# A change to a kernel

A Trainium2 kernel in raw Bass. Each change is traced through the code before it is run; then its result is given, and at the end why.

## The inputs

From the reference program:

~~~python
kernel_name = 'mk_xattn_ffn_d1_seqx_r4_3b9cda'
~~~

The reference program's inputs, by name, type and shape:

~~~text
x: float32 [8, 256, 512]
ctx_2048: float32 [8, 256, 512]
mask_Bx1x2048_fk1: float32 [8, 1, 512]
L0_xattn_Wq: float32 [256, 256]
L0_xattn_bq: float32 [256]
L0_xattn_Wk: float32 [256, 256]
L0_xattn_bk: float32 [256]
L0_xattn_Wv: float32 [256, 256]
L0_xattn_bv: float32 [256]
L0_ffn_router_w: float32 [8, 512]
L0_ffn_shared_gate: float32 [352, 512]
L0_ffn_shared_up: float32 [352, 512]
L0_ffn_shared_down: float32 [512, 352]
L0_ffn_w_gate: float32 [8, 352, 512]
L0_ffn_w_up: float32 [8, 352, 512]
L0_ffn_w_down: float32 [8, 512, 352]
~~~

## The kernel

This version passes the check below. Parts that the changes do not touch are left out, as marked.

~~~python
import concourse.bass as bass
from concourse import mybir
from contextlib import ExitStack
F32 = mybir.dt.float32
BF = mybir.dt.bfloat16
HF = mybir.dt.float16
U32 = mybir.dt.uint32
I32 = mybir.dt.int32
ALU = mybir.AluOpType
ACT = mybir.ActivationFunctionType
AX = mybir.AxisListType
B = 8
# ... lines 13 to 16 left out
NTILE = 39
NP = 20
NX = 53
QP = (0, 1, 0)
KP = (0, 0, 1)
NK = 55
IT = 1 / 8
IW = (128, 128, 96)
class Queue:
    def __init__(self):
        self.items = []
    def at(self, when, emit):
        self.items.append((when, len(self.items), emit))
# ... lines 30 to 39 left out
def xattn_moe(nc, x, ctx, mask, maskc, wqkv, bqk, bv, sg, su, sd, we, out):
# ... lines 41 to 45 left out
    yr = nc.dram_tensor("scr_yr", (2048, T), BF, kind="Internal").ap()
    ys = nc.dram_tensor("scr_ys", (128 * NTILE, T), BF, kind="Internal").ap()
    stack = ExitStack()
    with stack:
# ... lines 50 to 55 left out
        identb = sb("identb", [128, 128], BF)
# ... lines 57 to 62 left out
        BIG = sb("BIG", [128, 8, 4352], BF)
# ... lines 64 to 88 left out
        STG = [big[:, 17792:20672].bitcast(F32), xfl[:, 4096:5504], xfl[:, 5632:7168]]
# ... lines 90 to 94 left out
        MX = sb("MX", [128, 2, 16], F32)
        NMP = sb("NMP", [128, 2, 4, 8], HF)
        NT = sb("NT", [8, 2, T], HF)
        IX = sb("IX", [128, NTILE], U32)
# ... lines 99 to 106 left out
        NMR = sb("NMR", [128, 2, 4], F32)
        iotai = sb("iotai", [128, NTILE], I32)
        iotaf = sb("iotaf", [128, NTILE], F32)
        rev8 = sb("rev8", [128, 8], F32)
        M8 = sb("M8", [128, 16, 2], F32)
        SL = sb("SL", [128, 2, 16], U32)
        ET = sb("ET", [128, NTILE], I32)
        RR1, NMR1 = (TB[:, i:i + 16].rearrange("p (a b) -> p a b", a=4) for i in (2016, 2032))
        ZC, ZI, ZO = TB[:, 2008:2012], TB[:, 2012:2016], TB[:, 2007:2008]
        PS = stack.enter_context(nc.psum_tensor("PS", [128, 8, T], F32))
        AVB = 7
        ef = E[:, :, :, :].rearrange("p a b c -> p (a b c)")
        MK = ef[:, 1536:1568]
        Z = ef[:, 1568:1664].rearrange("p (k t) -> p k t", k=3)
        ZP = ef[:, 1664:1760].bitcast(HF).rearrange("p (r k t) -> p r k t", r=2, k=3)
        yT = [v.rearrange("p (r k t) -> p r k t", r=2, k=4) for v in
              (big[:, 17664:21760].bitcast(HF), big[:, 13312:17408].bitcast(HF),
               E[:, 2, :, :].rearrange("p k t -> p (k t)").bitcast(HF),
               E[:, 3, :, :].rearrange("p k t -> p (k t)").bitcast(HF))]
        def pair16(v):
            return v.bitcast(HF).rearrange("p (r t) -> p r t", r=2)
        TH = WP[:, 2048:3072].rearrange("p (a n) -> p a n", a=2)
        Y = [CT[:, :, :, :].rearrange("p a b n -> p (a b) n"), XN[:, :, :, :].rearrange("p a b n -> p (a b) n")]
        YBF = [v.rearrange("p (a t) -> p a t", a=4) for v in
               (ML[:, 0, 0:2, :].rearrange("p a t -> p (a t)").bitcast(BF), big[:, 21760:23808],
                ML[:, 0, 0:2, :].rearrange("p a t -> p (a t)").bitcast(BF),
                E[:, 0, 0:2, :].rearrange("p a t -> p (a t)").bitcast(BF))]
        HS = WP[:, 0:2048].rearrange("p (r a n) -> p r a n", r=2, a=2)
        HS2 = ML[:, 1, :, :]
        H2 = (3, 0, 1, 2)
        at = [0]
        def table(shape, dt=F32, rows=128):
            n = 1
            for k in shape:
                n *= k
            v = TB[0:rows, at[0]:at[0] + n]
            at[0] += n
            if dt is not F32:
                v = v.bitcast(dt)
            return v if len(shape) == 1 else v.rearrange("p (a b) -> p a b", a=shape[0])
        LG = table([T], rows=8)
        OH = [table([16, 8]), table([16, 8])]
        LE, LX = (TM[:, i:i + 4, :].rearrange("p b t -> p (b t)").rearrange("p (a b) -> p a b", b=8) for i in (0, 4))
        MM, PF, TT, S0, S1, PO = (table([16, 8]) for _ in range(6))
        LT, EQ = PF, TT
        LM, LS, LY = (S1[:, i:i + 2, :].rearrange("p a b -> p (a b)") for i in (0, 2, 4))
        CM = TB[:, at[0] - 512:at[0] - 512 + 8 * NTILE].rearrange("p (a b) -> p a b", b=8)
        NI = table([8], I32)
        TC, I0, I1, BX = (table([8]) for _ in range(4))
        SF = table([2, 16])
        EF = table([NTILE])
        tri, ones = table([128]), table([128])
        assert at[0] <= 2007
        i128 = bvB[:, 0:64].bitcast(HF)
        tok = bvB[:, 64:72].bitcast(HF)
        TI = bvB[:, 80:112].bitcast(U32)
        TF, RF = bvB[:, 112:144], bvB[:, 144:176]
        rv = rev8[:, :].rearrange("p (o a) -> p o a", o=1).broadcast_to([128, 16, 8])
        cf = CT[:, :, :, :].rearrange("p a b n -> p (a b n)").bitcast(BF)
        xf = XN[:, :, :, :].rearrange("p a b n -> p (a b n)").bitcast(BF)
        XS = [cf[:, 1024 * i:1024 * i + 1024].rearrange("p (a n) -> p a n", a=2) for i in range(2)]
        XT = [cf[:, 2048 + 1024 * i:3072 + 1024 * i].rearrange("p (k n) -> p k n", k=4) for i in range(2)]
        YS = [xf[:, 1024 * i:1024 * i + 1024].rearrange("p (a n) -> p a n", a=2) for i in range(2)]
        ORT = xf.bitcast(HF).rearrange("p (s r) -> p s r", s=32)
        OTT = cf[:, 2048:2048 + 32 * NTILE].bitcast(HF).rearrange("p (s t) -> p s t", s=32)
        HT = [xf[:, 2048 + 768 * i:2816 + 768 * i].rearrange("p (k n) -> p k n", k=3) for i in range(2)]
        HE = E[:, 2, 0, 0:384].bitcast(BF).rearrange("p (a n) -> p a n", a=2)
        GB = [E[:, i, :, :].rearrange("p a t -> p (a t)").bitcast(BF)[:, 512 * j:512 * j + 512]
              for i in (0, 3) for j in range(8)]
        def qb(u):
            return (u % 3 - 1) % 3
        s = {n: sem(n) for n in (
            "we", "tr", "M", "rt", "i128", "oh", "yb", "xt", "xte", "g2", "th2", "h2", "d2", "de2", "ga", "hp", "ht", "hte",
            "w1", "w2", "tm", "xd", "fr0", "fr1", "pt0", "pt1",
# ... lines 181 to 187 stand in the diff
        s_pw = [sem(f"pw{i}") for i in range(2)]
        s_ld = [sem(f"ld{i}") for i in range(3)]
        s_nl = [sem(f"nl{i}") for i in range(2)]
        s_u = [sem(f"u{i}") for i in range(2)]
        s_ua = [sem(f"ua{i}") for i in range(2)]
        s_ys = [sem(f"ys{i}") for i in range(2)]
        s_yr = [sem(f"yr{i}") for i in range(2)]
        s_xs = [sem(f"xs{i}") for i in range(2)]
        s_g = [sem(f"gth{i}") for i in range(16)]
        pe, act, dve, pool, sp = (Queue() for _ in range(5))
        dch, pch = Chain(s["dch"]), Chain(s["pch"])
        ring, mring = [], []
        for g in range(NG):
            for st in range(4):
                for jj in range(2):
                    ring.append((g / 2 + (st + .5 * jj) * IT, ("x", g, st, jj)))
                    for a in range(2):
                        mring.append((g / 2 - 1 + (st + .1 + .5 * jj + .01 * a) * IT, ("s", g, st, jj, a)))
            ring.append((g / 2 - 1 + 5.75 * IT, ("n", g)))
        for w in range(NU):
            ring += [(w - 3 + 3.75 * IT, ("q", w, 0)), (w - 3 + 4.75 * IT, ("q", w, 1)),
                     (w - 3 + 6.75 * IT, ("k", w, 0)), (w - 3 + 7.75 * IT, ("k", w, 1))]
            tv = -1 - .25 * IT if w == 1 else w - 2 + .75 * IT
            mring += [(tv, ("v", w, 0)), (tv + (.1 if w == 1 else 2) * IT, ("v", w, 1))]
        mring.append((-3 + 3.6 * IT, ("w",)))
        mring.append((-1.26, ("z",)))
        for b in range(B):
            mring.append((2 * b - 3 + 3.7 * IT if b == 0 else 2 * b - 4 + 5.8 * IT, ("f", b)))
        ring.sort()
        mring.sort()
        zi = {name: i for i, (_, name) in enumerate(ring)}
        yi = {name: i for i, (_, name) in enumerate(mring)}
        when_at = {name: t for t, name in ring + mring}
        NRING, NMX = len(ring), len(mring)
        def slot(name):
            return 3 + 2 * (zi[name] % 2)
        def take_slot(e, name):
            if zi[name] >= 2:
                e.wait_ge(s["rc"], zi[name] - 1)
        def take_bank(e, name):
            if yi[name] >= 3:
                e.wait_ge(s["mc"], yi[name] - 2)
        def load_x(b):
            def emit(e):
                if b >= 4:
                    e.wait_ge(s["sw"], 3)
                e.dma_start(X[:, 2 * b:2 * b + 2, :], x[b].rearrange("(o p) t -> p o t", p=128)).then_inc(s_x[b], 16)
            return emit
        def load_source(e, b):
            e.dma_start(CT[:, b % 2, :, :], ctx[b].rearrange("(o p) t -> p o t", p=128)).then_inc(s_ct[b % 2], 16)
        def load_mask(e, b):
            e.dma_start(MB[:, b % 2, :], mask[b:b + 1, :].broadcast_to([128, T])).then_inc(s_mb[b % 2], 16)
        def load_one(e):
            load_x(1)(e)
            load_source(e, 1)
            load_mask(e, 1)
        def sp_setup(e):
            load_x(0)(e)
            e.dma_start(WQ[:, 0, :, :], wqkv[:, 0]).then_inc(s["w"], 16)
            e.dma_start(bqkc[:, :], bqk).then_inc(s["w"], 16)
            load_source(e, 0)
            e.dma_start(WQ[:, 1, :, :], wqkv[:, 1]).then_inc(s["w1"], 16)
            e.dma_start(MK[:, :], mask.rearrange("b (c t) -> (b c) t", t=32)).then_inc(s["msk"], 16)
            load_mask(e, 0)
            e.dma_start(WQ[:, 2, :, :], wqkv[:, 2]).then_inc(s["w2"], 16)
            e.dma_start(bvB[:, :], bv.broadcast_to([128, 256])).then_inc(s["cst"], 16)
            e.dma_start(smc[:, :], maskc).then_inc(s["cst"], 16)
        def load_tm(e):
            m8 = mask.rearrange("b (c t) -> b c t", t=32)
            for b in range(B):
                e.dma_start(TM[:, b, :], m8[b:b + 1].broadcast_to([8, 16, 32])).then_inc(s["tm"], 16)
        sp.at(0.3, load_tm)
        for b in range(2, B):
            sp.at(2 * b - 6 + .02, load_x(b))
# ... lines 262 to 267 left out
        def pool_setup(e):
# ... lines 269 to 281 left out
            e.memset(identb[:, :], 0.0).then_inc(s["id"], 1)
            e.wait_ge(s["id"], 5)
            e.affine_select(out=identb[:, :], in_=identb[:, :], compare_op=ALU.not_equal, fill=1.0, base=0,
                            pattern=[[-1, 128]], channel_multiplier=1).then_inc(s["id"], 1)
            e.iota(iotai[:, :], [[1, NTILE]], base=0, channel_multiplier=0).then_inc(s["id"], 1)
# ... lines 287 to 311 left out
        def dve_aux(e):
# ... lines 313 to 317 left out
            dch.step(e, e.tensor_scalar(Z[:, 2, :], MK[:, :], -1.0, 32000.0, ALU.add, ALU.mult))
            dch.step(e, e.tensor_copy(ZP[:, 0, :, :], Z[:, :, :]))
            e.tensor_tensor(ZP[:, 1, :, :], Z[:, :, :], ZP[:, 0, :, :], ALU.subtract).then_inc(s["ax"], 1)
        dve.at(-10.8, dve_aux)
        def norm(n, tA, tP, tN):
            k = 2 if n < 8 else 4
            x0 = 2 * n if n < 8 else 4 * (n - 8)
            def first_three(e):
                e.wait_ge(s["a"], 4 * (n - 7) - 1)
                e.wait_ge(s["lnB"], n)
                for i in range(3):
                    dch.step(e, e.bn_stats(ST6[:, i, :], X[:, x0 + i, :]))
            def stage_a(e):
# ... lines 331 to 336 left out
                for i in range(3 if n == 11 else 0, k):
                    dch.step(e, e.bn_stats(ST6[:, i, :], X[:, x0 + i, :]))
# ... lines 339 to 341 left out
            def stage_p(e):
# ... lines 343 to 347 left out
                pch.step(e, e.tensor_scalar(v, MV[:, 0:k, 1], 1e-5, None, ALU.add))
                pch.step(e, e.tensor_tensor(r, v, mhalf[:, 0:k], ALU.pow))
                pch.step(e, e.tensor_tensor(t, r, r, ALU.mult))
                pch.step(e, e.tensor_tensor(t, t, v, ALU.mult))
                pch.step(e, e.tensor_scalar(t, t, -0.5, 1.5, ALU.mult, ALU.add))
                pch.step(e, e.tensor_tensor(rr, r, t, ALU.mult))
                pch.step(e, e.tensor_tensor(t, MV[:, 0:k, 0], rr, ALU.mult))
# ... lines 355 to 357 left out
            def normalise(e):
# ... lines 359 to 363 left out
                else:
                    if n >= 10:
                        e.wait_ge(s["gu"], tuse[n - 10] + 1)
                        e.wait_ge(s["yb"], n - 9)
                    elif n == 8:
# ... lines 369 to 382 left out
            def other_half(e):
                e.wait_ge(s["lnB"], n + 1)
                e.wait_ge(s["gu"], tuse[1] + 1)
# ... lines 386 to 390 left out
            if n == 11:
                dve.at(tA - 2.9 * dt_, first_three)
                dve.at(tN - .13 * dt_, other_half)
# ... lines 394 to 397 left out
        def weight_norms():
            name = ("w",)
            bank = yi[name] % 3
# ... lines 401 to 406 left out
            def mm(e):
                e.wait_ge(s["sw2"], 1)
                e.wait_ge(s["oo"], 1)
                for i in range(2):
                    for o in range(2):
                        for kt in range(2):
                            ins = e.matmul(PS[:, bank, 2 * i + o:2 * i + o + 1], SQW[:, i, kt, 128 * o:128 * o + 128],
# ... lines 414 to 416 left out
            def fetch(e):
                e.wait_ge(s["mp"], yi[name] + 1)
                dch.step(e, e.tensor_copy(NQK, PS[:, bank, 0:4]))
# ... lines 420 to 422 left out
            def base_q(e):
                e.wait_ge(s["mc"], yi[name] + 1)
                pch.step(e, e.tensor_scalar(BB, BB, 512.0, None, ALU.mult))
                pch.step(e, e.tensor_tensor(IQ, NQK[:, 0:2], BB[:, 0:2], ALU.add))
                pch.step(e, e.tensor_scalar(IQ, IQ, 1e-30, None, ALU.max))
                pch.step(e, e.tensor_tensor(IQ, IQ, PW[:, 0:2], ALU.pow))
                pch.step(e, e.tensor_scalar(IQ, IQ, 8.0, None, ALU.mult))
            pool.at(when_at[name] + .3 * IT, base_q)
        def balance(b):
            name = ("f", b)
            bank = yi[name] % 3
# ... lines 434 to 443 left out
            def mm(e):
                take_bank(e, name)
                e.wait_ge(s["sqa"], b + 1)
                for kt in range(2):
                    ins = e.matmul(PS[:, bank, 0:1], OO, SQA[:, b % 2, kt:kt + 1], start=(kt == 0), stop=(kt == 1))
                ins.then_inc(s["mp"], 1)
            pe.at(when_at[name], mm)
            def fetch(e):
# ... lines 452 to 454 left out
                e.tensor_tensor(KN, NQK[:, 2:4], PS[:, bank, 0:1].broadcast_to([128, 2]), ALU.mult)\
                    .then_inc(s["mc"], 1)
            dve.at(when_at[name] + DA, fetch)
            def ratio(e):
# ... lines 459 to 461 left out
                pch.step(e, e.tensor_tensor(KN, KN, BB[:, 2:4], ALU.add))
                pch.step(e, e.tensor_scalar(KN, KN, 1e-30, None, ALU.max))
                pch.step(e, e.tensor_tensor(KN, KN, PW[:, 2:4], ALU.pow))
# ... lines 465 to 470 left out
            def columns(e):
                e.wait_ge(s["krr"], b + 1)
                e.tensor_tensor(bq, bqkc[:, 0:2], r8, ALU.mult)
                pch.step(e, e.tensor_scalar(sk, sk, 256.0, None, ALU.mult))
                e.tensor_tensor(bk, bqkc[:, 2:4], sk, ALU.mult).then_inc(s["bal"], 1)
            pool.at(when_at[name] + .32 * IT, columns)
        def split_shared():
            name = ("z",)
            bank = yi[name] % 3
            sizes = (1440, 1408, 1536)
            outs = [swh[:, 0:2880], swh[:, 2880:5696], swh[:, 5696:8768]]
            rows = [v.rearrange("p (k i) -> p k i", k=4) for v in (STG[0], outs[0][:, 0:1440])]
            full = [(STG[0], outs[0][:, 0:1440])] + [(STG[m], outs[m][:, 0:sizes[m]]) for m in (1, 2)]
            cells = [(rows[0][:, :, 0:352], rows[1][:, :, 0:352], 352 * 512, 64.0),
                     (rows[0][:, :, 352:360], rows[1][:, :, 352:360], 8 * 512, 64.0),
# ... lines 486 to 496 left out
            def mm(e):
                take_bank(e, name)
                e.wait_ge(s["zq"], 1)
                e.matmul(PS[:, bank, 0:4], OO, ZS, start=True, stop=True).then_inc(s["mp"], 1)
            pe.at(when_at[name], mm)
            def fetch(e):
                e.wait_ge(s["mp"], yi[name] + 1)
                for i, (_, _, count, _) in enumerate(cells):
                    ins = e.tensor_scalar(ZC[:, i:i + 1], PS[:, bank, i:i + 1], 1 / count, 1e-30, ALU.mult, ALU.max)
                ins.then_inc(s["mc"], 1)
            dve.at(when_at[name] + DA, fetch)
            def factor(e):
                e.wait_ge(s["mc"], yi[name] + 1)
                pch.step(e, e.tensor_tensor(ZC, ZC, mhalf[:, :], ALU.pow))
# ... lines 511 to 514 left out
            def upper(e):
# ... lines 516 to 520 left out
                for v, o in full:
                    e.activation(o, v, ACT.Copy).then_inc(s["zh"], 1)
# ... lines 523 to 531 left out
            def invert(e):
                e.wait_ge(s["zf"], 1)
                dch.step(e, e.reciprocal(ZI, ZC))
                dch.step(e, e.tensor_tensor(ZO, ZI[:, 2:3], ZI[:, 3:4], ALU.mult))
                dch.step(e, e.tensor_scalar(ZO, ZO, 0.5, None, ALU.mult))
# ... lines 537 to 569 left out
        def split_part(w, i):
            b = w // 2
            name = ("qk"[i], w, 1)
            chain = pch if w else dch
# ... lines 574 to 611 left out
        def project_v(w):
            b, half = w // 2, w % 2
            def part(j):
                name = ("v", w, j)
                st = 2 * half + j
                bank = yi[name] % 3
                def mm(e):
# ... lines 619 to 623 left out
                    for kt in range(2):
                        ins = e.matmul(PS[:, bank, 0:256], CT[:, b % 2, kt, 128 * st:128 * st + 128],
# ... lines 626 to 628 left out
                def evac(e):
# ... lines 630 to 634 left out
                    e.tensor_tensor(VT[:, b % 2, st, :, 0:16], PS[:, bank, 0:256].rearrange("p (h d) -> p h d", d=16),
# ... lines 636 to 654 left out
        def scores_max(g):
            u, j0 = g // 2, 2 * (g % 2)
            for tt in range(4):
                for jj in range(2):
                    for a in range(2):
                        name = ("s", g, tt, jj, a)
                        def mm(e, tt=tt, jj=jj, a=a, name=name):
# ... lines 662 to 664 left out
                            rows = slice(64 * a, 64 * a + NX)
                            e.matmul(PS[:, yi[name] % 3, :], QK[rows, qb(u), 0, j0 + jj, 128 * tt:128 * tt + 128],
                                     QK[rows, qb(u), 1, j0 + jj, :], start=True, stop=True).then_inc(s["mp"], 1)
# ... lines 668 to 675 left out
            def split(e):
# ... lines 677 to 679 left out
                top = MX[:, g % 2, :].rearrange("p (t a j) -> p t a j", t=4, a=2)
                p = NMP[:, g % 2, :, :].rearrange("p t (a q j) -> p t a q j", a=2, q=2)
                dch.step(e, e.tensor_scalar(p[:, :, :, 0, :], top, -1 / 32768, None, ALU.mult))
                e.scalar_tensor_tensor(p[:, :, :, 1, :], top, -1 / 32768, p[:, :, :, 0, :], ALU.mult, ALU.subtract)\
# ... lines 684 to 696 left out
            def evac(e):
# ... lines 698 to 700 left out
                e.activation(NT[:, g % 2, :], turned[:, 0:T], ACT.Copy).then_inc(s["rc"], 1)
# ... lines 702 to 709 left out
        def attend(g):
            u, j0, b = g // 2, 2 * (g % 2), g // 4
            t0 = g / 2
            for st in range(4):
                for jj in range(2):
                    name = ("x", g, st, jj)
                    def mm(e, st=st, jj=jj, name=name):
# ... lines 717 to 719 left out
                        for a in range(2):
                            rows = slice(64 * a, 64 * a + NK)
                            ins = e.matmul(PS[:, slot(name) + a, :],
                                           QK[rows, qb(u), 1, j0 + jj, 128 * st:128 * st + 128],
                                           QK[rows, qb(u), 0, j0 + jj, :], start=True, stop=True)
                        ins.then_inc(s["rp"], 1)
                    pe.at(when_at[name], mm)
                    def ex(e, st=st, jj=jj, name=name):
# ... lines 728 to 730 left out
                        elif st == 0 and jj == 0:
# ... lines 732 to 752 left out
            def evac(e):
# ... lines 754 to 756 left out
                e.activation(U[:, g % 2, :], PS[:, AVB, :], ACT.Copy).then_inc(s["ave"], 1)
# ... lines 758 to 762 left out
        def finish_unit(u):
# ... lines 764 to 778 left out
            def recip(e):
# ... lines 780 to 784 left out
                dch.step(e, e.reciprocal(RC[:, :], SM[:, :]))
# ... lines 786 to 798 left out
            def add(e):
# ... lines 800 to 802 left out
                pch.step(e, e.tensor_tensor(RB[:, :], A[:, u % 2, :], RB[:, :], ALU.mult))
# ... lines 804 to 829 left out
        seq = [("G", 0, 2), ("G", 1, 2), ("R", 0), ("T", 2, 0), ("T", 2, 1), ("G", 0, 0), ("R", 1), ("G", 2, 2),
               ("T", 3, 0), ("T", 3, 1), ("R", 2), ("G", 0, 1), ("G", 3, 2), ("R", 3), ("G", 1, 0), ("C",),
               ("G", 1, 1), ("G", 2, 0), ("G", 2, 1), ("G", 3, 0), ("I",), ("G", 3, 1)]
# ... lines 833 to 836 left out
        before = {q: max([p for p in guq[:i] if pair_of[p] == pair_of[q]], key=lambda p: gi[p], default=None)
                  for q, i in gi.items()}
        tq = {q: i for i, q in enumerate([q for q in guq if q[0] == "T"])}
        hq = {q: i for i, q in enumerate([q for q in guq if q[0] == "G"])}
# ... lines 841 to 845 left out
        base, dt_ = 17.0, 1 / 32
        tb = base + len(seq) * dt_ + 2
        def when(item):
            if item in early:
                return 15.15 + .22 * early.index(item)
            if item in last:
                return tb + NP + 2.1 + last.index(item) * 2.5
            if item == ("R", 3):
                return base + (seq.index(item) + 1.2) * dt_
            if item == ("C",):
                return base + (seq.index(item) + 1.5) * dt_
            return base + seq.index(item) * dt_
        def wait_pair(e, q):
# ... lines 859 to 862 left out
            elif pair_of[q] == 4 and p is None:
                e.wait_ge(s["rc"], NRING)
            elif p is None:
                e.wait_ge(s["mc"], NMX)
            elif p[0] == "T":
                e.wait_ge(s["te"], tq[p] + 1)
            else:
                e.wait_ge(s["hm"], hq[p] + 1)
        def wait_bank(e, q):
            if q == ("R", 0):
                e.wait_ge(s["rc"], NRING)
            elif q[0] == "C":
                e.wait_ge(s["ave"], NG)
            elif q[0] == "I":
                e.wait_ge(s["de"], copied)
            elif q[0] == "D" and dq[q] - ndq >= 4:
                e.wait_ge(s["de"], listed + dq[q] - ndq - 3)
        def bc(ap, n=16):
            return ap.rearrange("p (a o) -> p a o", o=1).broadcast_to([128, n, 8])
        def turn_block(blk, j):
            item = ("T", blk, j)
            pair = pair_of[item]
            def mm(e):
# ... lines 886 to 893 left out
                ins.then_inc(s["gu"], 1)
            pe.at(when(item), mm)
            hi, lo = (yT[blk][:, r, 2 * j:2 * j + 2, :] for r in range(2))
            src = PS[:, pair:pair + 2, :]
            def evac(e):
                e.wait_ge(s["gu"], gi[item] + 1)
# ... lines 900 to 906 left out
                else:
                    if j == 0:
                        e.wait_ge(s["av"], 4 * NG)
                    e.activation(hi, src, ACT.Copy).then_inc(s["y16"], 1)
            (dve if blk < 2 else act).at(when(item) + (.4 * IT if blk < 2 else .5 * dt_), evac)
            def rest(e):
                e.wait_ge(s["y16"], tq[item] + 1)
                e.tensor_tensor(lo, src, hi, ALU.subtract).then_inc(s["te"], 1)
            dve.at(when(item) + (.4 * IT if blk < 2 else .6 * dt_), rest)
        def shared_gate_up(blk, it):
            item = ("G", blk, it)
            pair = pair_of[item]
            w = IW[it]
            def mm(c, k):
                def f(e):
                    if c == 0 and k == 0:
                        wait_pair(e, item)
                        e.wait_ge(s["te"], 2 * (blk + 1))
# ... lines 925 to 931 left out
                    if c == 1 and k == 3:
                        ins.then_inc(s["gu"], 1)
                return f
            for c in range(2):
                for k in range(4):
                    pe.at(when(item) + (4 * c + k) * dt_ / 10, mm(c, k))
            def tanh(e):
                e.wait_ge(s["gu"], gi[item] + 1)
                if blk == 0:
                    e.wait_ge(s["zi"], 1)
                if it == 2:
                    if blk:
                        e.wait_ge(s["dn"], dq["R", blk - 1] + 1)
                    e.activation(LG, PS[96:104, pair, :], ACT.Identity, scale=ZI[96:104, 1:2]).then_inc(s["lg"], 1)
# ... lines 946 to 950 left out
                e.activation(TH[0:w, hq[item] % 2, :], PS[0:w, pair, :], ACT.Tanh, scale=ZI[0:w, 0:1]).then_inc(s["th"], 1)
            act.at(when(item) + .5 * dt_, tanh)
            if it == 2:
                dst = pair16(HS2[0:w, H2[blk], :])
            elif blk >= 2:
# ... lines 956 to 959 left out
            def hidden(e):
                e.wait_ge(s["th"], hq[item] + 1)
                e.scalar_tensor_tensor(full, full, 1.0, PS[0:w, pair + 1, :], ALU.add, ALU.mult).then_inc(s["hm"], 1)
            dve.at(when(item) + .7 * dt_, hidden)
            def upper(e):
# ... lines 965 to 971 left out
                elif blk >= 2:
# ... lines 973 to 977 left out
                e.activation(dst[:, 0, :], full, ACT.Copy).then_inc(s["hi"], 1)
            act.at(when(item) + .8 * dt_, upper)
# ... lines 980 to 982 left out
            pool.at(when(item) + .92 * dt_, lower)
        def router(blk):
            item = ("R", blk)
            bank = bank_of[item]
            def mm(e):
                e.wait_ge(s["lg"], blk + 1)
                wait_bank(e, item)
                for nt in range(4):
                    c = 32 * blk + 8 * nt
                    ins = e.transpose(PS[:, bank, c:c + 8], LG[:, 128 * nt:128 * nt + 128], ident[0:8, 0:8])
                ins.then_inc(s["dn"], 1)
            pe.at(when(item), mm)
        def choose():
            item = ("R", 3)
            bank = bank_of[item]
            def top2(e):
                e.wait_ge(s["dn"], dq[item] + 1)
                e.tensor_copy(LT, PS[:, bank, 0:128].rearrange("p (a b) -> p a b", a=16)).then_inc(s["de"], 1)
                e.wait_ge(s["de"], copied)
                dch.step(e, e.tensor_reduce(LM, LT, AX.X, ALU.max))
                e.tensor_tensor(LE, LT, bc(LM), ALU.subtract).then_inc(s["le"], 1)
                e.wait_ge(s["le"], 1)
                for c in range(2):
                    if c:
                        dch.step(e, e.scalar_tensor_tensor(LT, OH[0], -1e30, LE, ALU.mult, ALU.add))
                        dch.step(e, e.tensor_reduce(LS, LT, AX.X, ALU.max))
                        dch.step(e, e.tensor_tensor(EQ, LT, bc(LS), ALU.is_equal))
                    else:
                        dch.step(e, e.tensor_scalar(EQ, LE, 0.0, None, ALU.is_equal))
                    dch.step(e, e.tensor_tensor(EQ, EQ, rv, ALU.mult))
                    dch.step(e, e.tensor_reduce(LM, EQ, AX.X, ALU.max))
                    dch.step(e, e.tensor_tensor(OH[c], rv, bc(LM), ALU.is_equal))
                e.tensor_tensor(MM, OH[0], OH[1], ALU.add).then_inc(s["M"], 1)
                e.tensor_copy(M8[:, :, 1], LS).then_inc(s["top"], 1)
            dve.at(when(item) + .1 * dt_, top2)
            def ex(e):
                e.wait_ge(s["top"], 1)
                e.activation(M8[:, :, 1], M8[:, :, 1], ACT.Exp)
                e.activation(LX, LE, ACT.Exp).then_inc(s["rx"], 1)
            act.at(when(("G", 2, 0)) + .6 * dt_, ex)
            def weights(e):
                e.wait_ge(s["rx"], 1)
                dch.step(e, e.tensor_reduce(LY, LX, AX.X, ALU.add))
                dch.step(e, e.reciprocal(M8[:, :, 0], LY))
                e.tensor_tensor(M8[:, :, 1], M8[:, :, 1], M8[:, :, 0], ALU.mult).then_inc(s["top"], 1)
            dve.at(when(("G", 2, 0)) + .8 * dt_, weights)
        def route():
            item = ("C",)
            r = dq[item]
            bank = bank_of[item]
            def mm(e):
# ... lines 1034 to 1037 left out
                e.matmul(PS[:, bank, 0:128], tri, m, start=True, stop=True)
                e.matmul(PS[:, bank, 128:256], ones, m, start=True, stop=True).then_inc(s["dn"], 1)
            pe.at(when(item), mm)
            def slots(e):
                st = dch.step
                e.wait_ge(s["dn"], r + 1)
                e.tensor_copy(PF, PS[:, bank, 0:128].rearrange("p (a b) -> p a b", a=16))
                e.tensor_copy(TT, PS[:, bank, 128:256].rearrange("p (a b) -> p a b", a=16)).then_inc(s["de"], 1)
                e.wait_ge(s["de"], counted)
# ... lines 1047 to 1073 left out
            dve.at(when(item) + .1 * dt_, slots)
            runs = []
            def owners(e):
                inc = runs[0]
                dch.step(e, e.tensor_tensor(CM, bc(iotaf[:, :], NTILE),
                                            inc.rearrange("p (o a) -> p o a", o=1).broadcast_to([128, NTILE, 8]),
                                            ALU.is_ge))
                dch.step(e, e.tensor_reduce(EF, CM, AX.X, ALU.add))
                e.tensor_scalar(ET[:, :], EF, 7.0, 4352.0, ALU.min, ALU.mult).then_inc(s["rt"], 1)
            dve.at(when(("G", 2, 0)) + .79 * dt_, owners)
            def one_hots(e):
                st = dch.step
                sf = SF.rearrange("p a b -> p (a b)")
                e.wait_ge(s["i128"], 6)
                e.wait_ge(s["gu"], tuse[3] + 1)
# ... lines 1089 to 1094 left out
                st(e, e.tensor_tensor(OTT, TF.rearrange("p (s o) -> p s o", o=1).broadcast_to([128, 32, NTILE]),
                                      iotaf[:, :].rearrange("p (o t) -> p o t", o=1).broadcast_to([128, 32, NTILE]),
                                      ALU.is_equal))
                for c in range(2):
                    o = OTT[:, 16 * c:16 * c + 16, :]
                    ins = e.tensor_tensor(o, o, tok.rearrange("p (s o) -> p s o", o=1).broadcast_to([128, 16, NTILE]),
                                          ALU.mult)
                ins.then_inc(s["oh"], 1)
            dve.at(when(("G", 2, 0)) + .75 * dt_, one_hots)
        def invert_slots():
            item = ("I",)
            r = dq[item]
            bank = bank_of[item]
            def mm(e):
                e.wait_ge(s["oh"], 1)
                wait_bank(e, item)
                for k in range(32):
                    ins = e.matmul(PS[:, bank, 0:NTILE], ORT[:, k, :], OTT[:, k, :], start=(k == 0), stop=(k == 31))
                ins.then_inc(s["dn"], 1)
            pe.at(when(item), mm)
            def evac(e):
                e.wait_ge(s["dn"], r + 1)
                e.tensor_copy(IX[:, :], PS[:, bank, 0:NTILE]).then_inc(s["de"], 1)
            dve.at(when(item) + .1 * dt_, evac)
# ... lines 1119 to 1135 left out
        def shared_down(blk, nt):
            item = ("D", blk, nt)
            r = dq[item]
            bank = bank_of[item]
            def mm(e):
                if nt == 0:
                    e.wait_ge(s["h"], hq["G", blk, 1] + 1)
                    e.wait_ge(s["h"], hq["G", blk, 0] + 1)
                if item == last[0]:
                    e.wait_ge(s["de2"], NTILE)
                    e.wait_ge(s["xte"], NP)
                    e.wait_ge(s["hte"], NTILE)
                wait_bank(e, item)
                n = slice(128 * nt, 128 * nt + 128)
                for it in range(3):
                    h = pair16(HS2[0:96, H2[blk], :] if it == 2 else
                               HS[:, blk, it, :] if blk < 2 else E[:, 1, 2 * (blk - 2) + it, :])
                    for a, c in ((0, 0), (0, 1), (1, 0)):
                        ins = e.matmul(PS[:, bank, :], h[:, a, n], sdw[0:IW[it], c, it, :],
                                       start=(it == a == c == 0), stop=(it == 2 and a == 1))
                ins.then_inc(s["dn"], 1)
            pe.at(when(item), mm)
            def evac(e):
                e.wait_ge(s["dn"], r + 1)
                e.wait_ge(s["ba"], 4 * blk + nt + 1)
                acc = X[:, 4 * blk + nt, :]
                e.scalar_tensor_tensor(acc, PS[:, bank, :], ZO, acc, ALU.mult, ALU.add).then_inc(s["de"], 1)
            dve.at(tb + NP + 3.0 + 2 + 1.95 * last.index(item), evac)
        def add_base(blk, nt):
            def f(e):
# ... lines 1166 to 1169 left out
                e.activation(x, x, ACT.Identity, bias=NMR1[:, blk, nt:nt + 1], scale=RR1[:, blk, nt:nt + 1])\
                    .then_inc(s["ba"], 1)
            return f
        def narrow(blk):
            def f(e):
                e.wait_ge(s["xn"], 8 + blk + 1)
                if blk == 3:
                    e.wait_ge(s["xd"], 1)
                if blk == 0:
                    e.wait_ge(s["pt0"], NU)
                    e.wait_ge(s["pt1"], NU)
                elif blk == 2:
                    e.wait_ge(s_yr[0], 16)
                elif blk == 3:
                    e.wait_ge(s["av"], 4 * NG)
                e.tensor_copy(YBF[blk], Y[blk % 2]).then_inc(s["yb"], 1)
            return f
        def store_rows(blk):
            def f(e):
                e.wait_ge(s["yb"], blk + 1)
                e.dma_start(yr[512 * blk:512 * blk + 512].rearrange("(a p) t -> p a t", p=128), YBF[blk])\
                    .then_inc(s_yr[blk % 2], 16)
            return f
        for q in early + seq + last:
            if q[0] == "T":
                turn_block(q[1], q[2])
            elif q[0] == "G":
                shared_gate_up(q[1], q[2])
            elif q[0] == "R":
                router(q[1])
            elif q[0] == "I":
                invert_slots()
            elif q[0] == "D":
                shared_down(q[1], q[2])
            else:
                choose()
                route()
        norm(8, 14.02, 14.05, 14.35)
        norm(9, 14.40, 14.42, 14.70)
        norm(10, 14.80, 14.85, 15.72)
        norm(11, when(("T", 2, 1)) + .65 * dt_, when(("G", 1, 2)) + .9 * dt_, when(("G", 0, 0)) + .85 * dt_)
        rows_at = (15.06, 15.4, when(("T", 2, 1)) + .9 * dt_, when(("T", 3, 1)) + .9 * dt_)
        for blk in range(4):
            pool.at(rows_at[blk], narrow(blk))
            sp.at(max(rows_at[blk], 16.9), store_rows(blk))
        for i in range(16):
            act.at(tb + 1 + i + .52, add_base(i // 4, i % 4))
        def early_expert(i):
            def f(e):
                if i <= 2:
                    e.wait_ge(s["rp"], zi["x", 31 if i else 29, 3, 1] + 1)
                if i == 7:
                    e.wait_ge(s["fr0"], NU)
                    e.wait_ge(s["fr1"], NU)
                if i == 3:
                    e.wait_ge(s["rc"], zi["k", 15, 1] + 1)
                    e.wait_ge(s["gu"], max(gi[q] for q in gi if q[1] == 1) + 1)
                if i == 4:
                    e.wait_ge(s["gu"], max(gi[q] for q in gi if q[1] == 0) + 1)
                if i == 5:
                    e.wait_ge(s_yr[1], 16)
                if i >= 5:
                    e.wait_ge(s["av"], 4 * NG)
                load_expert(i)(e)
            return f
        pool.at(15.3, early_expert(0))
        for n, i in enumerate((1, 2, 7, 6, 5)):
            pool.at(16.95 + n / 1000, early_expert(i))
        pool.at(when(("G", 3, 2)) + .3 * dt_, early_expert(4))
        pool.at(when(("G", 2, 0)) + .3 * dt_, early_expert(3))
        expert, regs = {}, []
        def gather_slots(j):
            def f(e):
                if j == 0:
                    e.wait_ge(s["de"], listed)
                    e.wait_ge(s_yr[0], 32)
                    e.wait_ge(s_yr[1], 32)
                if j >= 2:
                    e.wait_ge(s["xt"], j - 1)
# ... lines 1249 to 1265 stand in the diff
                                          XS[j % 2][:, a, 128 * k:128 * k + 128], identb[:, :])
# ... lines 1267 to 1276 stand in the diff
            def mm(e):
                if q == 0:
                    e.wait_ge(s["we"], 16 * NE)
                if q < 2:
# ... lines 1281 to 1288 stand in the diff
                expert[q] = e.snap(regs[q % 8], min_val=0, max_val=7 * 4352)
                for c in range(2):
                    for k in range(4):
                        ins = e.matmul(PS[:, 2 * a + c, 0:352], XT[j % 2][:, k, 128 * a:128 * a + 128],
                                       big[:, bass.ds(expert[q] + (1408 * c + 352 * k), 352)],
                                       start=(k == 0), stop=(k == 3))
                ins.then_inc(s["g2"], 1)
            pe.at(tb + j + .4 * a, mm)
            def tanh(e):
                e.wait_ge(s["g2"], q + 1)
                if q >= 2:
                    e.wait_ge(s["h2"], q - 1)
                else:
                    e.wait_ge(s["h"], len(hq) - 1 + q)
                e.activation(TH[:, a, 0:352], PS[:, 2 * a, 0:352], ACT.Tanh, scale=0.5).then_inc(s["th2"], 1)
            act.at(tb + j + .4 * a + .25, tanh)
            def hidden(e):
                if q == 0:
                    e.wait_ge(s["gu"], len(gi))
                    e.memset(HE[:, :, 352:384], 0.0).then_inc(s["hp"], 1)
                e.wait_ge(s["th2"], q + 1)
                if q >= 2:
                    e.wait_ge(s["ht"], q - 1)
                e.scalar_tensor_tensor(HE[:, a, 0:352], TH[:, a, 0:352], 1.0, PS[:, 2 * a + 1, 0:352],
                                       ALU.add, ALU.mult).then_inc(s["h2"], 1)
            dve.at(tb + j + .4 * a + .35, hidden)
        def turn_hidden(j, a):
            q = 2 * j + a
            bank = PS[:, 7, :].bitcast(BF)[:, 0:768].rearrange("p (k a n) -> p k a n", k=3, a=2)
            def mm(e):
                if q == 0:
                    e.wait_ge(s["hp"], 1)
                    e.wait_ge(s["de"], listed)
                else:
                    e.wait_ge(s["hte"], q)
                e.wait_ge(s["h2"], q + 1)
                for k in range(3):
                    ins = e.transpose(bank[:, k, a, :], HE[:, a, 128 * k:128 * k + 128], identb[:, :])
                ins.then_inc(s["ht"], 1)
            pe.at(tb + j + (.9 if a == 0 else 1.1), mm)
            def evac(e):
                e.wait_ge(s["ht"], q + 1)
                if q == 0:
                    e.wait_ge(s["yb"], 4)
                    e.wait_ge(s["gu"], tuse[3] + 1)
                if q >= 4:
                    e.wait_ge(s["d2"], q - 3)
                e.activation(HT[j % 2][:, :, 128 * a:128 * a + 128], bank[:, :, a, :], ACT.Copy)\
                    .then_inc(s["hte"], 1)
            act.at(tb + j + (.98 if a == 0 else 1.18), evac)
        def down(j, a):
            r = 2 * j + a
            def mm(e):
                e.wait_ge(s["hte"], r + 1)
                if r >= 2:
                    e.wait_ge(s["de2"], r - 1)
                for it in range(3):
                    ins = e.matmul(PS[:, 4 + a, :], HT[j % 2][:, it, 128 * a:128 * a + 128],
                                   big[:, bass.ds(expert[r] + (2816 + 512 * it), 512)],
                                   start=(it == 0), stop=(it == 2))
                ins.then_inc(s["d2"], 1)
            pe.at(tb + j + 1 + (.2 if a == 0 else .65), mm)
            def evac(e):
                e.wait_ge(s["d2"], r + 1)
                if r == 0:
                    e.wait_ge(s["yb"], 4)
                    e.wait_ge(s["gu"], tuse[3] + 1)
                if j >= 2 and a == 0:
                    e.wait_ge(s_ys[j % 2], 16 * (j // 2))
                e.tensor_scalar(YS[j % 2][:, a, :], PS[:, 4 + a, :], 0.5, None, ALU.mult).then_inc(s["de2"], 1)
            dve.at(tb + j + 1 + (.38 if a == 0 else .82), evac)
            if a == 1 or r == NTILE - 1:
                def store(e):
                    e.wait_ge(s["de2"], r + 1)
                    e.dma_start(ys[256 * j:128 * r + 128].rearrange("(a p) t -> p a t", p=128), YS[j % 2][:, 0:a + 1, :])\
                        .then_inc(s_ys[j % 2], 16)
                sp.at(tb + j + 1.9, store)
        def first_experts(e):
# ... lines 1367 to 1373 stand in the diff
            for a in range(min(2, NTILE - 2 * j)):
                gate_up(j, a)
                turn_hidden(j, a)
                down(j, a)
        te = tb + NP + 3.0
        def landed(n):
            return te + 3.2 + 1.25 * n
        def gather(i, c):
            n = 2 * i + c
            def f(e):
                if n == 0:
# ... lines 1385 to 1392 stand in the diff
            def add(e):
                e.wait_ge(s_g[n % 16], 16 * (n // 16 + 1))
                if c == 0:
                    e.wait_ge(s["de"], listed + i + 1)
                if c:
                    e.wait_ge(s["ga"], n)
                e.scalar_tensor_tensor(X[:, i, :], GB[n % 16], M8[:, i, c:c + 1], X[:, i, :],
                                       ALU.mult, ALU.add).then_inc(s["ga"], 1)
            dve.at(landed(n), add)
            if c:
                def store(e):
                    e.wait_ge(s["ga"], n + 1)
                    e.dma_start(out[i // 2, 128 * (i % 2):128 * (i % 2) + 128, :], X[:, i, :]).then_inc(s["out"], 16)
                sp.at(te + n + .7, store)
        for i in range(16):
            for c in range(2):
                gather(i, c)
        sp.at(1000, lambda e: e.wait_ge(s["out"], 16 * 16))
        block = stack.enter_context(nc.Block())
        @block.sync
        def _(eng):
            sp.run(eng)
        @block.tensor
        def _(eng):
            pe.run(eng)
        @block.scalar
        def _(eng):
            act.run(eng)
        @block.vector
        def _(eng):
            dve.run(eng)
        @block.gpsimd
        def _(eng):
            pool.run(eng)
def kernel(**inputs):
    import numpy as np
    import concourse.bacc as bacc
    from concourse.bass_utils import run_bass_kernel_spmd as run
    a = {k: np.asarray(v) for k, v in inputs.items()}
    c = np.ascontiguousarray
    p = "L0_xattn_"
    f = "L0_ffn_"
    def rows(w):
        return c(w.T.reshape(-1, 128, w.shape[0]).transpose(1, 0, 2))
    def down(w):
        t = np.zeros((384, w.shape[0]), w.dtype)
        t[:352] = w.T
        return t.reshape(3, 128, w.shape[0]).transpose(1, 0, 2).reshape(128, -1)
    mask = a["mask_Bx1x2048_fk1"].reshape(8, 512)
    arrays = {
        "x": c(a["x"]),
        "ctx": c(a["ctx_2048"]),
        "mask": c(mask),
        "maskc": c(mask.reshape(32, 128).T),
        "wqkv": c(np.stack([rows(a[p + n]) for n in ("Wq", "Wk", "Wv")], axis=1)),
        "bqk": c(np.concatenate([a[p + "bq"].reshape(2, 128).T, a[p + "bk"].reshape(2, 128).T], axis=1)),
        "bv": c(a[p + "bv"].reshape(1, 256)),
        "sg": c(rows(np.concatenate([a[f + "shared_gate"], a[f + "router_w"]], axis=0)).reshape(128, -1)),
        "su": c(rows(a[f + "shared_up"]).reshape(128, -1)),
        "sd": c(down(a[f + "shared_down"])),
        "we": c(np.stack([np.concatenate([rows(g).reshape(128, -1), rows(u).reshape(128, -1), down(d)], axis=1)
                          for g, u, d in zip(a[f + "w_gate"], a[f + "w_up"], a[f + "w_down"])])),
    }
    nc = bacc.Bacc("TRN2", target_bir_lowering=False, num_devices=1)
    args = {n: nc.dram_tensor(f"in_{n}", v.shape, mybir.dt.from_np(v.dtype), kind="ExternalInput").ap()
            for n, v in arrays.items()}
    out = nc.dram_tensor("out_0", (8, 256, 512), F32, kind="ExternalOutput").ap()
    xattn_moe(nc, out=out, **args)
    r = run(nc, [{f"in_{n}": v for n, v in arrays.items()}], core_ids=[0])
    return r.results[0]["out_0"]
~~~

## The check

Each version is built for the chip and then run in the instruction-level simulator with its race detector on. The run must end, and the outputs must be finite and agree with the reference within bounds. A version can fail by a data race, a semaphore race, a deadlock, NaN or inf, wrong values, a read of memory that it has not written, or a refusal by the build. The simulator fills memory that was never written with NaN and refuses most reads of bytes that still belong to an earlier tile.

## Change 1, to the kernel above

~~~diff
--- before.py
+++ after.py
@@ -181,7 +181,7 @@
             "w", "sw", "msk", "ax", "axw", "id", "vt1", "cst", "nm", "av",
             "rp", "rc", "mp", "mc", "oo", "sw2", "sqa", "sg", "zq", "zf", "zt", "zh", "zi", "hm", "hi", "y16", "krd", "krr", "bal",
             "ave", "vs", "sr", "rr", "rw", "rb", "a", "lnA", "lnB", "xn",
-            "dch", "pch", "gu", "te", "th", "h", "lg", "dn", "de", "ba", "y", "le", "rx", "top", "out")}
+            "dch", "pch", "gu", "te", "th", "h", "lg", "dn", "de", "ba", "y", "le", "rx", "top", "xt0", "xte0", "xsa", "out")}
         s_x = [sem(f"x{i}") for i in range(B)]
         s_ct = [sem(f"ct{i}") for i in range(2)]
         s_mb = [sem(f"mb{i}") for i in range(2)]
@@ -1249,17 +1249,24 @@
                 for a in range(min(2, NTILE - 2 * j)):
                     q = 2 * j + a
                     e.indirect_dma_start(XS[j % 2][:, a, :], None, yr,
-                                         bass.IndirectOffsetOnAxis(ap=IX[:, q:q + 1], axis=0)).then_inc(s_xs[j % 2], 16)
+                                         bass.IndirectOffsetOnAxis(ap=IX[:, q:q + 1], axis=0))\
+                        .then_inc(s_xs[j % 2] if q else s["xsa"], 16)
             pool.at(tb + j - 1.5 if j > 1 else when(("G", 3, 0)) + (.9 + .005 * j) * dt_, f)
         def turn_slots(j):
             bank = PS[:, 6, :].bitcast(BF)
             def mm(e):
-                e.wait_ge(s_xs[j % 2], 32 * (j // 2) + 16 * min(2, NTILE - 2 * j))
                 if j == 0:
                     e.wait_ge(s["de"], listed)
                     e.wait_ge(s["id"], 6)
-                else:
-                    e.wait_ge(s["xte"], j)
+                    for a in range(2):
+                        e.wait_ge(s_xs[0] if a else s["xsa"], 16)
+                        for k in range(4):
+                            ins = e.transpose(bank[:, 256 * k + 128 * a:256 * k + 128 * a + 128],
+                                              XS[0][:, a, 128 * k:128 * k + 128], identb[:, :])
+                        ins.then_inc(s["xt"] if a else s["xt0"], 1)
+                    return
+                e.wait_ge(s_xs[j % 2], 32 * (j // 2) + 16 * min(2, NTILE - 2 * j) - (0 if j % 2 else 16))
+                e.wait_ge(s["xte"], j)
                 for k in range(4):
                     for a in range(2):
                         ins = e.transpose(bank[:, 256 * k + 128 * a:256 * k + 128 * a + 128],
@@ -1267,10 +1274,17 @@
                 ins.then_inc(s["xt"], 1)
             pe.at(tb + j - .65, mm)
             def evac(e):
+                rows = bank.rearrange("p (k n) -> p k n", k=4)
+                if j == 0:
+                    e.wait_ge(s["xt0"], 1)
+                    e.activation(XT[0][:, :, 0:128], rows[:, :, 0:128], ACT.Copy).then_inc(s["xte0"], 1)
+                    e.wait_ge(s["xt"], 1)
+                    e.activation(XT[0][:, :, 128:256], rows[:, :, 128:256], ACT.Copy).then_inc(s["xte"], 1)
+                    return
                 e.wait_ge(s["xt"], j + 1)
                 if j >= 2:
                     e.wait_ge(s["g2"], 2 * (j - 1))
-                e.activation(XT[j % 2], bank.rearrange("p (k n) -> p k n", k=4), ACT.Copy).then_inc(s["xte"], 1)
+                e.activation(XT[j % 2], rows, ACT.Copy).then_inc(s["xte"], 1)
             act.at(tb + j - .5 if j else when(("G", 3, 1)) + .6 * dt_, evac)
         def gate_up(j, a):
             q = 2 * j + a
@@ -1281,8 +1295,13 @@
                     e.wait_ge(s["hm"], max(hq[p] for p in hq if pair_of[p] == 2 * q) + 1)
                 if q >= 2:
                     e.wait_ge(s["h2"], q - 1)
+                if q == 0:
+                    e.wait_ge(s["xte0"], 1)
+                elif q == 1:
+                    e.wait_ge(s["xte"], 1)
                 if a == 0:
-                    e.wait_ge(s["xte"], j + 1)
+                    if j:
+                        e.wait_ge(s["xte"], j + 1)
                     if j and j % 4 == 0:
                         n = min(8, NTILE - q)
                         e.reg_load(regs[0:n], ET[0:1, q:q + n])
@@ -1367,7 +1386,7 @@
             e.wait_ge(s["rt"], 1)
             regs.extend(e.alloc_register(f"expert{i}") for i in range(8))
             e.reg_load(regs, ET[0:1, 0:8])
-        pe.at(when(("G", 3, 1)) - .01 * dt_, first_experts)
+        pe.at(when(("G", 3, 1)) + .55 * dt_, first_experts)
         for j in range(NP):
             gather_slots(j)
             turn_slots(j)
@@ -1385,8 +1404,10 @@
                     e.wait_ge(s_ys[0], 8 * NP)
                     e.wait_ge(s_ys[1], 8 * NP)
                     e.wait_ge(s["h"], len(hq))
+                if n >= 16:
+                    e.wait_ge(s["ga"], n - 15)
                 if n and n % 8 == 0:
-                    e.wait_ge(s["ga"], n)
+                    e.wait_ge(s_g[(n - 1) % 16], 16 * ((n - 1) // 16 + 1))
                 e.indirect_dma_start(GB[n % 16], None, ys,
                                      bass.IndirectOffsetOnAxis(ap=SL[:, c, i:i + 1], axis=0)).then_inc(s_g[n % 16], 16)
             pool.at(te + n, f)
~~~

### Trace

1. Hunks in order:
   - `s` gains "xt0", "xte0", "xsa".
   - The gather for q=0 now increments `xsa`. q=1 still increments `s_xs[0]`.
   - `turn_slots(0)` on PE transposes in two halves, a=0 and a=1, both into PSUM bank 6, signalling `xt0` and then `xt`. For j≥1 the `s_xs` threshold is 16 lower when j is even.
   - The j=0 evacuation on ACT becomes two activations, signalling `xte0` and then `xte`.
   - `gate_up` waits on `xte0` for q=0, on `xte` ≥ 1 for q=1, and on `xte` ≥ j+1 for j≥1.
   - `first_experts` moves from -.01 to +.55 dt_ of ("G",3,1).
   - The final gathers wait on `ga` ≥ n-15 from n=16. At n=8, 16, 24 they wait on the previous gather's semaphore instead of `ga` ≥ n.

2. Names. The printed lists hold `xs0`, `xs1`, `xt`, `xte` and `x0`..`x7`, and none equals a new name. Three more semaphores is small growth.

3. Gather counts.
   - `xsa` gets 16, once.
   - `s_xs[0]` gets 16 from q=1, then 32 for each of j=2,4,…,18.
   - j=2 waits on 32·1+32-16 = 48 = 16+32.
   - j=18 waits on 288+32-16 = 304 = 16+9·32.
   - Odd j=1 waits on 32, which q=2 and q=3 give.
   - j=19 waits on 288+16·1 = 304, and nine pairs plus one single tile give 304.
   
   Each wait equals the complete sum of what has been issued, so no partial DMA count can meet it.

4. Could gather j=2 increment `s_xs[0]` before PE's wait for 16 at a=1? It needs `xt` ≥ 1 (`e.wait_ge(s["xt"], j - 1)`). That increment rides on the a=1 transposes, which follow that wait. The same wait covers reuse of XS[0]: PE matmul-type instructions complete in program order, so the a=0 half has been read as well.

5. PE at j=0 waits on `de` ≥ listed and `id` ≥ 6, then on `xsa` ≥ 16. It writes columns 256k..256k+127 (bf16) of bank 6 and increments `xt0`. It then waits on `s_xs[0]` ≥ 16 and writes columns 256k+128..256k+255 of the same bank 6. The view is 1024 bf16 = 2048 bytes, exactly one bank, on all 128 partitions.

6. ACT at j=0 does `e.wait_ge(s["xt0"], 1)` and then reads `rows[:, :, 0:128]`, which are columns 256k..256k+127 of bank 6. Do those bytes overlap the a=1 write? No, they are disjoint. Does anything order the two accesses? Between the `xt0` increment and the a=1 transposes PE waits only on `s_xs[0]`, a DMA completion. It never waits on `xte0` there. ACT's first read waits only on `xt0`. So the ACT read and the PE writes are unordered, in the same bank and all four quadrants.

7. Is that harmful? The Trainium skill's PSUM page says any two of TensorE, ScalarE and VectorE on one bank × quadrant at once raise `PSUM_COLLISION`, at disjoint columns too, and that colliding reads return wrong data. Its rule is to guard by bank, not by address. The old code met it: all eight transposes came first, then `xt`, then one ACT read, and j≥1 waited on `xte` ≥ j.

8. Can the accesses meet in time? The ACT read covers 512 elements per partition: about 186+0.83·512 ≈ 610 ns. If gather q=1 has landed by the time the a=0 transposes end, PE starts a=1 at once and lies inside the read. If it lands over 0.6 µs later, they miss each other. The two gathers are issued back to back on Pool, so either is possible, and no semaphore forbids the overlap.

9. Does nearby code keep a bank discipline? `turn_hidden` puts a=0 and a=1 in different columns of bank 7, and q waits on `hte` ≥ q, so ACT has finished before PE writes the other half. `gate_up` uses banks 2a and 2a+1 and waits on `h2` ≥ q-1. In `turn_block`, DVE's `rest` waits on `y16` after the read. The new split is the exception among the printed lines.

10. XT[0]. For q=0 `gate_up` reads columns 0:128, written before `xte0`. For q=1 it reads 128:256, written before `xte`=1. ACT's second write lies in SBUF columns that q=0 does not read. XT overlaps OTT, which `invert_slots` reads; both new evacuations follow transposes issued after PE's `de` ≥ listed wait, so OTT is dead. XT[0] is rewritten at j=2 after `g2` ≥ 2. `xte` still rises once per j, so `turn_slots(1)`'s `xte` ≥ 1 waits for both halves.

11. Deadlock. The ACT evacuation sits at ("G",3,1)+.6, before `upper` at +.8, as before. PE's j=0 turn at tb-.65 precedes `gate_up`'s `hm` wait at tb. It needs gathers, `de` and `id`, none of which needs that ACT entry in the printed lines. `first_experts` now falls between mm(1,1) at .5 and mm(1,2) at .6; its `rt` comes from DVE's `owners`, placed at ("G",2,0). `expert[0]` is snapped only at tb, later. No cycle is found.

12. Final gathers. GB[n%16] at n=16 needs add 0, and `ga` ≥ 1 gives it. n=31 needs add 15, and `ga` ≥ 16 gives it. Throttle waits: n=8 on `s_g[7]` ≥ 16, n=16 on `s_g[15]` ≥ 16, n=24 on `s_g[7]` ≥ 32. Gather 23 is issued after the n=8 wait in Pool order, so thresholds are unambiguous. Gathers 8..15 lose `ga` ≥ 8. Their E[3] buffers held yT[3], whose PE reads precede the expert stores waited for at n=0. The printed `s_ys` and `h` waits remain.

13. Weighing: counts, XT reuse and GB reuse close. The finding left is bank 6, written by PE for a=1 while ACT may read the a=0 half, with only `xt0` and a DMA semaphore around them. It is met before any value reaches an output. The forecast is a data race of the PSUM bank kind. What doubt remains is that the bytes are disjoint and the overlap depends on gather timing.

Verdict before the run: it fails with a data race (chance of passing: 34 in 100).

### Result

The version failed with a data race.

~~~text
PsumBankConflict: PSUM bank conflict (core 0): PE WRITE(PS) and the earlier Activation READ(PS) both use PSUM bank 6, partitions 0-31, and nothing orders them: the earlier instruction is Activation instruction #473 and engine PE is only synchronized with Activation instructions through #470.
Prior Instruction I-9534 : ACT Activation wait:S[xt0]>=1 out=[dt.bfloat16@CT_set+2048:[[4096, 128], [256, 4], [1, 128]]] in=[dt.bfloat16@PS_set+6144:[[8192, 128], [256, 4], [1, 128]], 0, 1, 0] func=ActivationFunctionType.Copy  update:S[xte0]++1
Current Instruction I-4458 :  PE Matmult wait:S[xs0]>=16 out=[dt.bfloat16@PS_set+6272:[[8192, 128], [1, 128]]] in=[dt.bfloat16@identb_set:[[128, 128], [1, 128]], dt.bfloat16@CT_set+512:[[4096, 128], [1, 128]]] start_tensor_calc=True stop_tensor_calc=True is_transpose=True tile_size=(128, 128) tile_position=(0, 0) 
~~~

## Trying a fix

Step 6 found this fault. Activation #473, I-9534, waits xt0>=1 and reads PS_set+6144, the a=0 half. PE's I-4458 writes PS_set+6272, the a=1 half, after only xs0>=16, with PE synchronized through #470. PE needs xte0 between the halves.

~~~diff
--- before.py
+++ after.py
@@ -1261,4 +1261,6 @@
                     for a in range(2):
                         e.wait_ge(s_xs[0] if a else s["xsa"], 16)
+                        if a:
+                            e.wait_ge(s["xte0"], 1)
                         for k in range(4):
                             ins = e.transpose(bank[:, 256 * k + 128 * a:256 * k + 128 * a + 128],
~~~

The first ACT read of bank 6 now ends before PE writes the a=1 half, and `xte` already orders the second read before j=1. ACT needs only `xt0` to signal `xte0`, and PE has signalled that before it waits, so no cycle arises. No count changes, and the separate gather waits stay. The remaining risk is a later fault in the final gathers or in left-out lines; their printed counts close. Chance of passing: 88 in 100.

The patched version passed the check.

The run confirms that `xte0` closes the bank 6 conflict in the simulator; the patched version was not run on a chip. This is a cure. It gives up overlap between ACT's first read and the a = 1 transposes, but keeps the separate gather waits. The forecast's "ACT needs only `xt0`" is too narrow: ACT's earlier tanh also waits on `gu`, which PE signals earlier. The `ga` hunks were not tested alone.

## Why change 1 failed

The deciding rule, in both the message and the Trainium skill's PSUM page, is that two engines must be ordered per bank and quadrant, not per byte. Before the change all eight transposes came before `xt`, one ACT read followed it, and PE held j ≥ 1 with `xte`.

A chip would be harmed when the two overlap: the PSUM page gives `PSUM_COLLISION` and wrong read data.

The trace in hindsight. Steps 5 to 7 decided it, and they hold.

The result settles the doubt left in steps 8 and 13: the checker demands an ordering and objects despite disjoint bytes. The patched version keeps the gather counts, the `first_experts` move and the `ga` changes, so its pass agrees with steps 3, 11 and 12 in the simulator. Steps 11 and 12 rested partly on left-out lines. Whether the two accesses overlap in time on a chip was not tested.

To carry over. When a PSUM evacuation is split so that another engine reads the first half early, check that TensorE's writes of the second half go to another bank, go to other quadrants of that bank, or wait for that read. Disjoint columns of one bank in the same quadrant do not suffice.
